# A change to a kernel

A Trainium2 kernel in raw Bass. Each change is traced through the code before it is run; then its result is given, and at the end why.

## The inputs

From the reference program:

~~~python
kernel_name = 'mk_adj_ffn_d2_adj_r2_b71f40'
~~~

The reference program's inputs, by name, type and shape:

~~~text
x: float32 [32, 256, 128]
adj: float32 [32, 256, 256]
L0_gnn_w_se: float32 [3, 128]
L0_gnn_b_se: float32 [3]
L0_gnn_conv1_w: float32 [128, 128, 1]
L0_gnn_bn1_g: float32 [128]
L0_gnn_bn1_b: float32 [128]
L0_gnn_bn1_m: float32 [128]
L0_gnn_bn1_v: float32 [128]
L0_gnn_conv2_w: float32 [128, 128, 17]
L0_gnn_bn2_g: float32 [128]
L0_gnn_bn2_b: float32 [128]
L0_gnn_bn2_m: float32 [128]
L0_gnn_bn2_v: float32 [128]
L0_gnn_w_msg: float32 [128, 128]
L0_gnn_b_msg: float32 [128]
L0_gnn_w_ih: float32 [384, 256]
L0_gnn_b_ih: float32 [384]
L0_gnn_w_hh: float32 [384, 128]
L0_gnn_b_hh: float32 [384]
L0_ffn_W_in: float32 [128, 644]
L0_ffn_conv_w: float32 [384, 4]
L0_ffn_conv_b: float32 [384]
L0_ffn_dt_bias: float32 [4]
L0_ffn_A_log: float32 [4]
L0_ffn_D: float32 [4]
L0_ffn_norm_w: float32 [256]
L0_ffn_W_out: float32 [256, 128]
L0_ffn_W_lin: float32 [128, 128]
L0_ffn_b_lin: float32 [128]
L1_gnn_weight: float32 [128, 128]
L1_gnn_bias: float32 [128]
L1_ffn_router_w: float32 [8, 128]
L1_ffn_w1: float32 [8, 341, 128]
L1_ffn_w2: float32 [8, 128, 341]
L1_ffn_w3: float32 [8, 341, 128]
~~~

## The kernel

This version passes the check below. Parts that the changes do not touch are left out, as marked.

~~~python
from contextlib import ExitStack
import concourse.bass as bass
from concourse import mybir
F32 = mybir.dt.float32
F32R = mybir.dt.float32r
ACT = mybir.ActivationFunctionType
ALU = mybir.AluOpType
AX = mybir.AxisListType
P = 128
BS = 32
N = 256
T = 4
G = 2
S = T * P
STEPS = BS * N // S
NT = STEPS * T
EPS = 1e-5
class Step:
    def __init__(self, u, p, steps=STEPS, mod=2):
# ... lines 20 to 23 left out
    def live(self):
        return not isinstance(self.t, int) or 0 <= self.t < self.steps
def run_steps(eng, body, lags, steps=STEPS, mod=2):
# ... lines 27 to 34 left out
def need(eng, sem, count):
    if isinstance(count, int) and count <= 0:
        return
    eng.wait_ge(sem, count)
# ... lines 39 to 87 left out
def gnn_phase(nc, x_dram, adjT_dram, adj_dram, w, X, norm, eye):
    TAPS = 17
    EVEN, ODD = (TAPS + 1) // 2, TAPS // 2
    PAD = TAPS // 2
    M = N // 2
# ... lines 93 to 97 left out
    with ExitStack() as ctx:
# ... lines 99 to 116 left out
        adjT = sb("adjT", [P, 2, G, 2, N])
        adj = sb("adj", [P, 2, T, N])
        summed = sb("summed", [P, 2, N])
# ... lines 120 to 127 left out
        h1f = sb("h1f", [P, 2, G, MP])
        h1 = pair("h1", [P, 2, G, MP])
        hsf = sb("hsf", [P, G, MS])
        hs = pair("hs", [P, G, MS])
        Bo = sb("Bo", [P, G, M])
        even, odd = sb("even", [P, G, M]), sb("odd", [P, G, M])
# ... lines 134 to 142 left out
        E = sb("E", [P, G, 2, N])
        Am = sb("Am", [P, G, 2, N])
        A = pair("A", [P, G, 2, N])
# ... lines 146 to 158 left out
        p_sum, p_Bo = (p_conv2[:, k * G * M:(k + 1) * G * M].rearrange("p (g m) -> p g m", g=G) for k in range(2))
# ... lines 160 to 164 left out
        p_dist = ph.psum("p_dist", [P, G, 2, N])
        p_Ae = p_dist[:, 1].rearrange("p a n -> p (a n)")[:, 0:G * ME].rearrange("p (g m) -> p g m", g=G)
# ... lines 167 to 193 left out
        back_done, x_updated = sem("back_done"), sem("x_updated")
# ... lines 195 to 201 left out
        def _(sp):
            def body(s):
                if s.live():
# ... lines 205 to 211 left out
                    sp.dma_start(adjT[:, s.p], adjT_dram[bass.ts(s.t, G)].rearrange("g (a m) n -> m g a n", m=P)).then_inc(adj_in[s.p], 16)
                    hold(sp, deg_done, T * (s.t - 1))
                    sp.dma_start(adj[:, s.p], adj_dram[bass.ts(s.t, G)].rearrange("g (a n) m -> n (g a) m", n=P)).then_inc(rows_in[s.p], 16)
# ... lines 215 to 218 left out
        def _(pool):
# ... lines 220 to 225 left out
            def body(s):
# ... lines 227 to 230 left out
                if isinstance(s.t, int) and s.t == 0:
# ... lines 232 to 250 left out
                    taps = stages[CONV2][:].rearrange("p (k d) -> p k d", k=TAPS)
                    sums = tap_sums[:].rearrange("p (k d) -> p k d", k=EVEN)
                    pool.tensor_tensor(sums[:, 0:ODD], taps[:, 0:2 * ODD:2], taps[:, 1:2 * ODD:2], ALU.add).then_inc(sums_ready, 1)
                    pool.tensor_copy(sums[:, ODD], taps[:, 2 * ODD]).then_inc(sums_ready, 1)
# ... lines 255 to 273 left out
        def _(act):
# ... lines 275 to 283 left out
            def body(s):
# ... lines 285 to 299 left out
                if b.live():
                    act.wait_ge(v_ready, 2 * (b.t + 1))
                    need(act, n_done, b.t)
                    act.activation(xcf[:], v[:], ACT.Relu, bias=scales[:, 3:4]).then_inc(xc_hi_f, 1)
                    act.activation(xc.hi[:], v[:], ACT.Relu, bias=scales[:, 3:4]).then_inc(xc_hi_f, 1)
                if b.live():
                    act.wait_ge(ghn_done, b.t + 1)
                    need(act, rg_ready, b.t)
                    act.activation(gh[:], p_n[:], ACT.Identity, bias=scales[:, 6:7], scale=0.5).then_inc(gh_ready, 1)
                if s.live():
                    act.wait_ge(lr_done, s.t + 1)
                    need(act, q_ready, s.t)
                    act.activation(t1[:], p_lr[0:64, :], ACT.Identity, bias=lr_cols[:, 0:1]).then_inc(t1_ready, 1)
# ... lines 313 to 317 left out
                    p1 = p_conv1[:].rearrange("p (g m e) -> p e g m", g=G, e=2)
                    for h in (h1f, h1.hi):
                        act.activation(h[:, :, :, INNER], p1, ACT.Relu, bias=scales[:, 2:3], scale=scales[:, 0:1]).then_inc(h1_hi_f, 1)
# ... lines 321 to 344 left out
                if b.live():
                    act.wait_ge(r_done, b.t + 1)
                    need(act, rg_ready, b.t)
                    act.activation(tr[:], p_r[:], ACT.Tanh, bias=scales[:, 4:5], scale=0.5).then_inc(tr_ready, 1)
                    act.wait_ge(z_done, b.t + 1)
                    need(act, g_ready, b.t)
                    act.activation(tz[:], p_z[:], ACT.Tanh, bias=scales[:, 5:6], scale=0.5).then_inc(tz_ready, 1)
                    act.wait_ge(u_ready, b.t + 1)
                    need(act, hT_ready, b.t)
                    act.activation(tn[:], n_arg[:], ACT.Tanh, bias=vecs[:, B_IH + 2:B_IH + 3]).then_inc(tn_ready, 1)
# ... lines 355 to 364 left out
        def _(dve):
            def body(s):
# ... lines 367 to 395 left out
                if b.live():
# ... lines 397 to 403 left out
                    v4, x4 = (r.rearrange("p (g m e) -> p e g m", g=G, e=2) for r in (v[:], xf[:, b.p]))
# ... lines 405 to 422 left out
                if c.live():
                    dve.wait_ge(back_done, c.t + 1)
                    xt = X[:, bass.ts(c.t, T), :].rearrange("p t d -> p (t d)")
                    dve.tensor_tensor(xt, xt, p_back, ALU.add).then_inc(x_updated, 1)
                if a.live():
# ... lines 428 to 433 left out
                    bb = b_msg[:].rearrange("p (a d) -> p a d", a=1).broadcast_to([P, T, P])
# ... lines 435 to 456 left out
                if b.live():
# ... lines 458 to 460 left out
                    if c.live():
                        dve.wait_ge(x_updated, c.t + 1)
                        need(dve, next_norm, c.t)
                    dve.scalar_tensor_tensor(out=v[:], in0=tr[:], scalar=1.0, in1=gh[:], op0=ALU.add, op1=ALU.mult).then_inc(rg_ready, 1)
                if c.live():
                    if not b.live():
                        dve.wait_ge(x_updated, c.t + 1)
# ... lines 468 to 486 left out
        def _(pe):
            pe.wait_ge(eye_in, 16)
            def body(s):
                b, c = s.back(1), s.back(2)
                first = isinstance(b.t, int) and b.t == 0
                def distances(q):
                    pe.wait_ge(right_ready, q.t + 1)
                    need(pe, x_updated, q.t - 1)
                    need(pe, v_ready, 2 * q.t)
                    for g in range(G):
                        for a in range(2):
                            m0 = g * N + a * P
                            last = pe.matmul(p_dist[:, g, a, :], left[L0:L0 + KD, m0:m0 + P], right[:, g * N:(g + 1) * N], start=True, stop=True)
# ... lines 500 to 525 left out
                if b.live():
# ... lines 527 to 529 left out
                    for g in range(G):
                        for a in range(2):
                            last = product(pe, p_nmp[:, g * N:(g + 1) * N], msg[:, 2 * g + a, :], A[:, g, a, :], a == 0, a == 1)
# ... lines 533 to 560 left out
                    last.then_inc(msg_done, 1)
                if b.live():
                    pe.wait_ge(xc_split, b.t + 1)
                    pe.wait_ge(nmp_split, b.t + 1)
                    for k, (bank, done) in enumerate(((p_r, r_done), (p_z, z_done), (p_n, n_done))):
                        if bank is p_n:
                            pe.wait_ge(gh_ready, b.t + 1)
                        product(pe, bank[:], w_ih[:, k * P:(k + 1) * P], xc[:, :], bank is p_n, False)
                        product(pe, bank[:], w_ih[:, (3 + k) * P:(4 + k) * P], nm[:, :], False, True).then_inc(done, 1)
                if s.live() and not (isinstance(s.t, int) and s.t == 0):
                    distances(s)
            run_steps(pe, body, 2)
HEADS = 4
HD = 64
DI = HEADS * HD
DS = 64
XBC = DI + 2 * DS
TAPS = 4
DT, NEG_CUM = 0, 1
def mamba_weights(nc, ctx, w):
    shapes = {
        "w_in": ([P, DI + XBC], w["W_in_zx"]),
        "w_outT": ([P, DI], w["W_outT"]),
        "w_lin": ([P, P], w["W_lin"]),
        "vecs": ([P, 3 * TAPS + 3 + 2], w["mamba_vecs"]),
        "D": ([P, 2], w["D"]),
        "never": ([P, P], w["never"]),
        "b_lin": ([P, P], spread(w["b_lin"])),
    }
    return {name: (ctx.enter_context(nc.sbuf_tensor("m_" + name, shape, F32)), src) for name, (shape, src) in shapes.items()}
def mamba_phase(nc, w, next_weights, X, XT, table, norm, inv, cum_dram, eye):
    SILU, DEC, W_LAG, Y_LAG, GATED, OUT = 1, 1, 2, 2, 3, 4
    NB = 3 * P
    SEQ_ROWS = P - HEADS
    with ExitStack() as ctx:
        ph = Phase(nc, ctx, "m_")
        sb, sem = ph.sb, ph.sem
        w_in, w_outT, w_lin, vecs, D, never, b_lin = (next_weights[name][0] for name in ("w_in", "w_outT", "w_lin", "vecs", "D", "never", "b_lin"))
        w_dt = sb("w_dt", [P, SEQ_ROWS + P])
        per_row = sb("per_row", [P, 2])
        A_pos = sb("A_pos", [P, 1])
        ones_row = sb("ones_row", [P, N])
        dt_, dA, cum_ = (sb(s, [P, N]) for s in ("dt", "dA", "cum_rows"))
        w_out = sb("w_out", [P, 2, P])
        minus_half, ones, eps = sb("minus_half", [P, T]), sb("ones", [P, 1]), sb("eps", [P, 1])
        cum = sb("cum", [P, 2, HEADS, S])
        late = sb("late", [P, 2, HEADS, G, P])
        c_ = sb("c", [P, 2, 3, G, N])
        xs = sb("xs", [P, 3, 2, S])
        zs = sb("zs", [P, 3, 2, S])
        Bt, Ct = sb("Bt", [DS, 2, S]), sb("Ct", [DS, 2, S])
        xdt = sb("xdt", [P, 2, T, DI])
        dec = sb("dec", [P, G, HEADS, NB])
        W = sb("W", [P, 2, G, HEADS, NB])
        skip = sb("skip", [P, 2, P])
        y2 = sb("y2", [P, 2, 2, S])
        sq = sb("sq", [P, 2, S])
        sqs = sb("sqs", [P, S])
        ms, rs = sb("ms", [P, 2, T]), sb("rs", [P, 2, T])
        stats = sb("stats", [P, T, 6])
        xn = y2[:].rearrange("p a k s -> p (a k s)")[:, 0:3 * S].rearrange("p (b t d) -> p b t d", b=3, t=T)
        logs, rough, vr, vrr = (sqs[:, k * P:(k + 1) * P].rearrange("p (k t) -> p k t", k=2) for k in range(4))
        absu, e_, l_, u_ = (sq[:, k // 2, k % 2 * N:(k % 2 + 1) * N] for k in range(4))
        p_x = ph.psum("p_x", [P, 3, S])
        p_zY = ph.psum("p_zY", [P, 2, S])
        p_hG = ph.psum("p_hG", [P, 2, S])
        p_o = ph.psum("p_o", [P, S])
        p_xh = p_hG[:].rearrange("p a b -> p (a b)").rearrange("p (t d) -> p t d", t=T)
        p_ss = p_zY[:, 0, 0:T]
        p_xT = [p_hG[:, 0], p_hG[:, 1], p_zY[:, 0]]
        p_w2 = p_zY[:, 1, 0:2 * P].rearrange("p (k d) -> p k d", k=2)
        p_dt = p_o[:, 0:N]
        p_turned = [bank.rearrange("p (c d) -> p c d", c=2) for bank in (p_hG[:, 0, 0:N], p_o[:, N:2 * N])]
        names = ("cleared rows_in next_loaded eps_ready ones_ready logs_done rough_done chain inv_ready xn_ready xT_done XT_ready dt_done A_ready "
                 "abs_ready e_ready l_ready u_ready dt_ready dA_ready cum_ready turned_done table_ready written "
                 "consts w2_done w2_ready x_done first_tap taps z_done zs_ready xs_ready B_ready C_ready xh_done xdt_ready G_done "
                 "masked first_late dec_ready W_ready Y_done y2_ready sq_ready sqs_ready ss_done ms_ready rs_ready out_done biased x_updated skip_ready stats_done mv_done")
        q = {s: sem(s) for s in names.split()}
        cum_in = [sem(f"cum_in{p}") for p in range(2)]
        block = ctx.enter_context(nc.Block())
# ... lines 641 to 646 stand in the diff
            sp.wait_ge(q["cleared"], 1)
            sp.dma_start(w_dt[:, SEQ_ROWS:P], w["W_dt"]).then_inc(q["rows_in"], 16)
            for dst, src in next_weights.values():
                sp.dma_start(dst[:], src).then_inc(q["next_loaded"], 16)
            sp.wait_ge(q["cum_ready"], 1)
            sp.dma_start(cum_dram.rearrange("h (j l) -> j h l", l=N), cum_[:]).then_inc(q["written"], 16)
            sp.wait_ge(q["next_loaded"], 16 * len(next_weights))
            sp.wait_ge(q["written"], 16)
            for s in range(STEPS):
                need(sp, q["dec_ready"], 16 * (s - 1))
                sp.dma_start(cum[:, s % 2], cum_dram[:, s * S:(s + 1) * S].partition_broadcast(P)).then_inc(cum_in[s % 2], 16)
        @block.gpsimd
        def _(pool):
            pool.memset(eps[:], EPS).then_inc(q["eps_ready"], 1)
            pool.memset(w_dt[:], 0.0).then_inc(q["cleared"], 1)
            pool.memset(ones_row[:], 1.0).then_inc(q["ones_ready"], 1)
            pool.memset(minus_half[:], -0.5).then_inc(q["consts"], 1)
            pool.memset(ones[:], 1.0).then_inc(q["consts"], 1)
            pool.wait_ge(q["consts"], 2)
            pool.wait_ge(q["next_loaded"], 16 * len(next_weights))
            pool.wait_ge(q["xn_ready"], NT)
            bb = b_lin[:].rearrange("p (a d) -> p a d", a=1).broadcast_to([P, 2, P])
            for i in range(END):
                s, o = i, i - OUT
                if live(o):
                    pool.wait_ge(q["sq_ready"], o + 1)
                    need(pool, q["ss_done"], o)
                    pool.tensor_tensor(sqs[:], sq[:, 0], sq[:, 1], ALU.add).then_inc(q["sqs_ready"], 1)
                if live(s):
                    pool.wait_ge(cum_in[s % 2], 16 * (s // 2 + 1))
                    rows = cum[:, s % 2].rearrange("p h (g b l) -> p h g b l", g=G, b=2)
                    for b in range(2 if s else 1):
                        out = rows[:, :, :, b] if b == 0 else late[:, s % 2]
                        pool.tensor_tensor(out, rows[:, :, :, b], never[:].rearrange("p (a b l) -> p a b l", a=1, b=1).broadcast_to([P, HEADS, G, P]), ALU.add).then_inc(q["masked"], 1)
                    for half in range(2):
                        xt = X[:, s * T + 2 * half:s * T + 2 * half + 2, :]
                        pool.tensor_tensor(xt, xt, bb, ALU.add).then_inc(q["biased"], 1)
                if live(o):
                    need(pool, q["x_updated"], T * (o - 1))
                    pool.wait_ge(q["ms_ready"], o + 1)
                    pool.tensor_tensor(rs[:, o % 2], ms[:, o % 2], minus_half[:], ALU.pow).then_inc(q["rs_ready"], 1)
        @block.scalar
        def _(act):
            act.preload_act_table_set("natural_log_exp_and_others")
            act.wait_ge(q["eps_ready"], 1)
            act.activation(logs[:], norm[:, 0:3:2], ACT.Ln, bias=eps[:, 0:1]).then_inc(q["logs_done"], 1)
            act.wait_ge(q["logs_done"], 1)
            act.activation(rough[:], logs[:], ACT.Exp, scale=-0.5).then_inc(q["rough_done"], 1)
            act.wait_ge(q["rows_in"], 16 * 2)
            act.activation(A_pos[:], per_row[:, 1:2], ACT.Exp).then_inc(q["A_ready"], 1)
            def first_taps(s):
                for k in range(3):
                    act.wait_ge(q["x_done"], 3 * s + k + 1)
                    last_tap = k * TAPS + TAPS - 1
                    act.activation(c_[:, s % 2, k], p_x[:, k].rearrange("p (g n) -> p g n", g=G), ACT.Identity, scale=vecs[:, last_tap:last_tap + 1],
                                   bias=vecs[:, 3 * TAPS + k:3 * TAPS + k + 1]).then_inc(q["first_tap"], 1)
            for s in range(STEPS):
                act.wait_ge(q["xT_done"], s + 1)
                act.activation(XT[:, s * S:(s + 1) * S], p_xT[s % 3], ACT.Copy).then_inc(q["XT_ready"], 1)
            act.wait_ge(q["dt_done"], 1)
            act.activation(absu[:], p_dt, ACT.Abs, bias=per_row[:, 0:1]).then_inc(q["abs_ready"], 1)
            act.wait_ge(q["abs_ready"], 1)
            act.activation(e_[:], absu[:], ACT.Exp, scale=-1.0).then_inc(q["e_ready"], 1)
            act.wait_ge(q["e_ready"], 1)
            act.activation(l_[:], e_[:], ACT.Ln, bias=1.0).then_inc(q["l_ready"], 1)
            act.wait_ge(q["next_loaded"], 16 * len(next_weights))
            first_taps(0)
            act.wait_ge(q["w2_done"], 1)
            for k in range(2):
                act.activation(w_out[:, k, :], p_w2[:, k], ACT.Copy, scale=vecs[:, 15 + k:16 + k]).then_inc(q["w2_ready"], 1)
            pieces = table[:].rearrange("p (j c) k h -> p k c j h", c=2)
            act.wait_ge(q["turned_done"], 1)
            for c in range(2):
                act.activation(pieces[:, DT, c], p_turned[DT][:, c].rearrange("p (j h) -> p j h", h=HEADS), ACT.Copy).then_inc(q["table_ready"], 1)
            act.preload_act_table(ACT.Silu)
            for i in range(END):
                s, d, y, o = i, i - DEC, i - GATED, i - OUT
                if live(d):
                    cc = c_[:, d % 2].rearrange("p k g n -> p k (g n)")
                    act.wait_ge(q["taps"], 9 * (d + 1))
                    need(act, q["Y_done"], d - 2)
                    need(act, q["xh_done"], d - 2)
                    act.activation(xs[:, d % 3], cc[:, 0:2], ACT.Silu).then_inc(q["xs_ready"], 1)
                    need(act, q["G_done"], d - 1)
                    act.activation(Bt[:, d % 2], cc[0:DS, 2], ACT.Silu).then_inc(q["B_ready"], 1)
                    act.activation(Ct[:, d % 2], cc[DS:P, 2], ACT.Silu).then_inc(q["C_ready"], 1)
                if live(s):
                    need(act, q["C_ready"], s - 1)
                    if s:
                        first_taps(s)
# ... lines 737 to 746 stand in the diff
                        act.activation(pieces[:, NEG_CUM, c], p_turned[NEG_CUM][:, c].rearrange("p (j h) -> p j h", h=HEADS), ACT.Copy, scale=-1.0).then_inc(q["table_ready"], 1)
                if live(d):
                    act.wait_ge(q["table_ready"], 4)
                    act.wait_ge(q["masked"], 2 * d + 1)
                    act.wait_ge(q["first_late"], 1)
                    need(act, q["W_ready"], 2 * d)
                    for g in range(G):
                        for h in range(HEADS):
                            rows = cum[:, d % 2, h, g * N:(g + 1) * N], late[:, d % 2, h, g]
# ... lines 756 to 762 stand in the diff
        @block.vector
        def _(dve):
            dve.wait_ge(q["eps_ready"], 1)
            dve.wait_ge(q["rough_done"], 1)
            dve.scalar_tensor_tensor(out=vr[:], in0=norm[:, 0:3:2], scalar=EPS, in1=rough[:], op0=ALU.add, op1=ALU.mult).then_inc(q["chain"], 1)
            dve.wait_ge(q["chain"], 1)
            dve.scalar_tensor_tensor(out=vrr[:], in0=vr[:], scalar=-0.5, in1=rough[:], op0=ALU.mult, op1=ALU.mult).then_inc(q["chain"], 1)
            dve.wait_ge(q["chain"], 2)
            dve.scalar_tensor_tensor(out=inv[:], in0=vrr[:], scalar=1.5, in1=rough[:], op0=ALU.add, op1=ALU.mult).then_inc(q["inv_ready"], 1)
            dve.wait_ge(q["inv_ready"], 1)
            for s in range(STEPS):
                need(dve, q["xT_done"], s - 2)
                for j in range(T):
                    t = s * T + j
                    dve.tensor_scalar(xn[:, s % 3, j, :], X[:, t, :], norm[:, 1, t:t + 1], inv[:, 1, t:t + 1], ALU.subtract, ALU.mult).then_inc(q["xn_ready"], 1)
            def later_taps(s):
                for tap in range(TAPS - 1):
                    shift = TAPS - 1 - tap
                    for k in range(3):
                        if tap == 0:
                            dve.wait_ge(q["first_tap"], 3 * s + k + 1)
                        else:
                            dve.wait_ge(q["taps"], 9 * s + 3 * (tap - 1) + k + 1)
                        out = c_[:, s % 2, k, :, shift:]
                        x = p_x[:, k].rearrange("p (g n) -> p g n", g=G)[:, :, 0:N - shift]
                        dve.scalar_tensor_tensor(out=out, in0=x, scalar=vecs[:, k * TAPS + tap:k * TAPS + tap + 1], in1=out, op0=ALU.mult, op1=ALU.add).then_inc(q["taps"], 1)
            dve.wait_ge(q["next_loaded"], 16 * len(next_weights))
            for k in range(2):
                dve.tensor_scalar(skip[:, k], eye[:], D[:, k:k + 1], None, ALU.mult).then_inc(q["skip_ready"], 1)
            dve.wait_ge(q["abs_ready"], 1)
            dve.tensor_scalar(u_[:], p_dt, per_row[:, 0:1], 0.0, ALU.add, ALU.max).then_inc(q["u_ready"], 1)
            dve.wait_ge(q["u_ready"], 1)
            dve.wait_ge(q["l_ready"], 1)
            dve.tensor_tensor(dt_[:], u_[:], l_[:], ALU.add).then_inc(q["dt_ready"], 1)
            dve.wait_ge(q["dt_ready"], 1)
            dve.wait_ge(q["A_ready"], 1)
            dve.tensor_scalar(dA[:], dt_[:], A_pos[:, 0:1], -1.0, ALU.mult, ALU.mult).then_inc(q["dA_ready"], 1)
            dve.wait_ge(q["dA_ready"], 1)
# ... lines 801 to 821 stand in the diff
                    need(dve, q["Y_done"], d - 1)
                    dt = table[:, d * T:(d + 1) * T, DT].rearrange("p t (h a) -> p t h a", a=1).broadcast_to([P, T, HEADS, HD])
                    dve.tensor_tensor(xdt[:, d % 2].rearrange("p t (h e) -> p t h e", h=HEADS), p_xh.rearrange("p t (h e) -> p t h e", h=HEADS), dt, ALU.mult).then_inc(q["xdt_ready"], 1)
                if d == 0:
                    dve.wait_ge(cum_in[0], 16)
                    rows = cum[:, 0].rearrange("p h (g b l) -> p h g b l", g=G, b=2)
                    dve.tensor_tensor(late[:, 0], rows[:, :, :, 1], never[:].rearrange("p (a b l) -> p a b l", a=1, b=1).broadcast_to([P, HEADS, G, P]), ALU.add).then_inc(q["first_late"], 1)
                if live(s) and s:
                    later_taps(s)
                if live(o):
                    dve.wait_ge(q["rs_ready"], o + 1)
                    dve.wait_ge(q["biased"], 2 * (o + 1))
# ... lines 834 to 840 stand in the diff
                        dve.bn_stats(stats[:, j], X[:, o * T + j, :]).then_inc(q["stats_done"], 1)
                    for j in range(T):
                        dve.wait_ge(q["stats_done"], o * T + j + 1)
                        dve.bn_aggr(norm[:, 1:3, o * T + j], stats[:, j]).then_inc(q["mv_done"], 1)
        @block.tensor
        def _(pe):
            def x_product(s):
                xT = XT[:, s * S:(s + 1) * S]
                for k in range(3):
                    pe.matmul(p_x[:, k], w_in[:, DI + k * P:DI + (k + 1) * P], xT, start=True, stop=True).then_inc(q["x_done"], 1)
            for i in range(STEPS + 1):
                s, b = i, i - 1
                if live(s):
                    pe.wait_ge(q["xn_ready"], T * (s + 1))
                    need(pe, q["XT_ready"], s - 2)
                    for j in range(T):
                        last = pe.transpose(p_xT[s % 3][:, j * P:(j + 1) * P], xn[:, s % 3, j, :], eye[:])
                    last.then_inc(q["xT_done"], 1)
                if live(b):
                    if b == 0:
                        pe.wait_ge(q["rows_in"], 16 * 2)
                    pe.wait_ge(q["XT_ready"], b + 1)
                    for g in range(G):
                        j = b * G + g
                        last = pe.matmul(p_dt, w_dt[:, SEQ_ROWS - HEADS * j:SEQ_ROWS - HEADS * j + P], XT[:, j * N:(j + 1) * N], start=j == 0, stop=j == BS - 1)
            last.then_inc(q["dt_done"], 1)
            pe.wait_ge(q["next_loaded"], 16 * len(next_weights))
            x_product(0)
            for k in range(2):
                last = pe.matmul(p_w2[:, k], w_outT[:, k * P:(k + 1) * P], w_lin[:], start=True, stop=True)
            last.then_inc(q["w2_done"], 1)
            pe.wait_ge(q["w2_ready"], 2)
            pe.wait_ge(q["XT_ready"], STEPS)
            for k in range(2):
                last = pe.matmul(p_zY[:, k], w_in[:, k * P:(k + 1) * P], XT[:, 0:S], start=True, stop=True)
            last.then_inc(q["z_done"], 1)
            def turn(src, k):
# ... lines 878 to 883 stand in the diff
            for i in range(END):
                s, d, v, o = i, i - DEC, i - Y_LAG, i - OUT
                if live(s) and s:
                    xT = XT[:, s * S:(s + 1) * S]
                    need(pe, q["taps"], 9 * s)
                    need(pe, q["first_tap"], 3 * s)
                    x_product(s)
                    if s == 1:
                        pe.wait_ge(q["cum_ready"], 1)
                        turn(cum_, NEG_CUM)
                    need(pe, q["zs_ready"], s)
                    need(pe, q["y2_ready"], s - 2)
                    for k in range(2):
# ... lines 897 to 914 stand in the diff
                    need(pe, q["W_ready"], 2 * d)
                    pe.wait_ge(q["xs_ready"], d + 1)
                    for j in range(T):
                        for k in range(2):
                            last = pe.transpose(p_xh[:, j, k * P:(k + 1) * P], xs[:, d % 3, k, j * P:(j + 1) * P], eye[:])
                    last.then_inc(q["xh_done"], 1)
# ... lines 921 to 927 stand in the diff
                    pe.wait_ge(q["xs_ready"], v + 1)
                    pe.wait_ge(q["skip_ready"], 2)
                    for g in range(G):
                        for h in range(HEADS):
                            k, p0 = h // 2, h % 2 * HD
                            hs = slice(h * HD, (h + 1) * HD)
                            l0 = g * N
                            pe.matmul(p_zY[p0:p0 + HD, k, l0:l0 + N], skip[:, k, p0:p0 + HD], xs[:, v % 3, k, l0:l0 + N], start=True, stop=False)
# ... lines 936 to 950 stand in the diff
TOPK = 2
H = 341
HP = H + 1
CH = [(0, P), (P, P), (2 * P, H - 2 * P)]
PASS = NT + EX
RUN = PASS - 1
SLOTS = TOPK * RUN
REGION = PASS * P
QUAD = 4
SPARE = PASS - NT
ROWS = EX * REGION + SPARE * P
NOWHERE = 1 << 20
RES, XN, ROW = 0, P + 4, 2 * P + 4
HOME, GATE = (P, P + 2), (P + 1, P + 3)
def expert_weights(nc, ctx):
    def pair(name, shape):
        return Pair(*(ctx.enter_context(nc.sbuf_tensor(f"{name}_{part}", shape, F32R)) for part in ("hi", "lo")))
    w2 = ctx.enter_context(nc.sbuf_tensor("w2", [P, len(CH), EX, P], F32))
    return pair("w1", [P, EX, HP]), pair("w3", [P, EX, HP]), w2
def dispatch_phase(nc, w, X, norm, dinv, rows, source, words, filled, pad_at, nothing, experts, adjT_dram, sorted_dram, eye):
    ADJ = 5
    XS, AGG, OUT = 0, 1, 2
    NORM2 = OUT + 1
    TURN2, COPY2, LOG, TAKE = OUT + 2, OUT + 3, OUT + 3, OUT + 4
    GROUP = 2
    TG = GROUP * T
    PICK, DEST = TAKE, TAKE + 1
    KE = TOPK * EX
    END = STEPS + DEST + 1
    w1, w3, w2 = experts
    with ExitStack() as ctx:
        ph = Phase(nc, ctx, "c_")
        sb, sem = ph.sb, ph.sem
        weight, bias = sb("weight", [P, P]), sb("bias", [P, P])
        router, rev = sb("router", [P, EX]), sb("rev", [P, EX])
        before, ones = sb("before", [P, P]), sb("ones", [P, P])
        slot_no = sb("slot_no", [P, PASS])
        bases = sb("bases", [P, KE])
        restart = sb("restart", [P, KE, TG + 1])
        token_i = sb("token_i", [P, NT], I32)
        dest = sb("dest", [P, TOPK, NT], I32)
        adjT = sb("adjT", [P, ADJ, G, 2, N])
        logs1, rough1, vr1, vrr1, inv1, scale1, shift1 = (sb(s, [P, NT]) for s in ("logs1", "rough1", "vr1", "vrr1", "inv1", "scale1", "shift1"))
        stats2 = sb("stats2", [P, 2, T, 6])
        mv = sb("mv", [P, 2, T, 2])
        logs, rough = sb("logs", [P, T]), sb("rough", [P, T])
        vr, vrr = sb("vr", [P, T]), sb("vrr", [P, T])
        scale, shift = sb("scale", [P, 2, T]), sb("shift", [P, 2, T])
        eps = sb("eps", [P, 1])
        xs = sb("xs", [P, 2, T, P])
        aggT = sb("aggT", [P, 2, S])
        xT2 = sb("xT2", [P, 2, S])
        full = [P, TG, EX]
        logits = sb("logits", [P, 2, TG, EX])
        gap, gap2, pick, ex = (sb(s, full) for s in ("gap", "gap2", "pick", "ex"))
        m1, m2, f1, f2, z, den, gate, e2 = (sb(s, [P, TG]) for s in ("m1", "m2", "f1", "f2", "z", "den", "gate", "e2"))
        hot = sb("hot", [P, 2, KE, TG + 1])
        upto = sb("upto", [P, 2, KE, TG + 1])
        where = sb("where", [P, KE, TG])
        dest_f = sb("dest_f", [P, TOPK, TG])
        count, tiles, ends = sb("count", [P, TOPK, EX]), sb("tiles", [P, TOPK, EX]), sb("ends", [P, TOPK, EX])
        tiles_i = sb("tiles_i", [P, TOPK, EX], I32)
        past, part = sb("past", [P, PASS, EX]), sb("part", [P, PASS, EX])
        exp_f, first = sb("exp_f", [P, PASS]), sb("first", [P, PASS])
        p_agg = [ph.psum(f"p_agg{p}", [P, S]) for p in range(2)]
        p_out = [ph.psum(f"p_out{p}", [P, S]) for p in range(2)]
        p_xT2 = ph.psum("p_xT2", [P, S])
        p_log = ph.psum("p_log", [P, T, EX])
        p_rank = ph.psum("p_rank", [P, KE, TG + 1])
        names = ("w_in bias_in picks_in early cleared bases_in carried logs1_done rough1_done norm1_ready stats2_done mv2_done logs_done rough_done "
                 "scale_ready shift_ready xs_ready agg_done aggT_ready out_done biased updated "
                 "xn2_ready xT2_done xT2_ready log_done log_ready chain gaps_ready ex_ready ranked dest_ready gates_ready "
                 "w_hi w_split scattered nothing_ready counted padded tokens_in")
        q = {s: sem(s) for s in names.split()}
        adjT_in = [sem(f"adjT_in{p}") for p in range(ADJ)]
        w_loaded = [sem(f"w_loaded{k}") for k in range(3)]
        block = ctx.enter_context(nc.Block(no_gpsimd_drain=True))
        weights = [(w["w1T"], w1), (w["w3T"], w3)]
        raw = [wk.lo[:, :, 0:H].bitcast(F32) for _, wk in weights]
        W_STEP = (STEPS, STEPS + 1)
        LO_STEP = (STEPS + 3, STEPS + 5)
        def live(s):
            return 0 <= s < STEPS
# ... lines 1034 to 1041 left out
        def _(sp):
            def load(i):
                sp.dma_start(adjT[:, i % ADJ], adjT_dram[i * G:(i + 1) * G].rearrange("g (a m) n -> m g a n", m=P)).then_inc(adjT_in[i % ADJ], 16)
            load(0)
            sp.dma_start(bias[:], spread(w["gcn_b"])).then_inc(q["bias_in"], 16)
# ... lines 1047 to 1053 left out
            for i in range(2, STEPS):
# ... lines 1055 to 1062 left out
            blank = nothing[:].rearrange("p (a d) -> p a d", a=1).broadcast_to([P, SPARE, ROW])
# ... lines 1064 to 1070 left out
        def _(pool):
            pool.memset(ones[:], 1.0).then_inc(q["early"], 1)
            pool.memset(eps[:], EPS).then_inc(q["early"], 1)
# ... lines 1074 to 1081 left out
            bb = bias[:].rearrange("p (a d) -> p a d", a=1).broadcast_to([P, T, P])
            for i in range(END + 1):
                for s in range(2 * i, min(2 * i + 2, STEPS)):
# ... lines 1085 to 1104 left out
        def _(act):
            act.preload_act_table_set("natural_log_exp_and_others")
            act.wait_ge(q["early"], 2)
            act.activation(logs1[:], norm[:, 2], ACT.Ln, bias=eps[:, 0:1]).then_inc(q["logs1_done"], 1)
            act.wait_ge(q["logs1_done"], 1)
            act.activation(rough1[:], logs1[:], ACT.Exp, scale=-0.5).then_inc(q["rough1_done"], 1)
            for i in range(END):
                s, a, c, e, f = i - XS, i - AGG, i - NORM2, i - COPY2, i - TAKE
                if live(c):
                    act.wait_ge(q["mv2_done"], T * (c + 1))
                    need(act, q["rough_done"], c)
                    act.activation(logs[:], mv[:, c % 2, :, 1], ACT.Ln, bias=eps[:, 0:1]).then_inc(q["logs_done"], 1)
                    act.wait_ge(q["logs_done"], c + 1)
                    need(act, q["scale_ready"], c)
                    act.activation(rough[:], logs[:], ACT.Exp, scale=-0.5).then_inc(q["rough_done"], 1)
# ... lines 1120 to 1128 left out
                if live(s):
                    need(act, q["agg_done"], s - 1)
                    act.wait_ge(q["norm1_ready"], 2)
                    for j in range(T):
                        t = s * T + j
                        act.activation(xs[:, s % 2, j], X[:, t], ACT.Identity, bias=shift1[:, t:t + 1], scale=scale1[:, t:t + 1]).then_inc(q["xs_ready"], 1)
# ... lines 1135 to 1139 left out
                if live(a):
                    need(act, q["out_done"], a - 1)
                    act.wait_ge(q["agg_done"], a + 1)
                    act.activation(aggT[:, a % 2], p_agg[a % 2][:], ACT.Copy).then_inc(q["aggT_ready"], 1)
                if live(c):
                    act.wait_ge(q["shift_ready"], c + 1)
                    for j in range(T):
                        t = c * T + j
                        act.activation(rows[:, t, XN:XN + P], rows[:, t, RES:RES + P], ACT.Identity, bias=shift[:, c % 2, j:j + 1], scale=scale[:, c % 2, j:j + 1]).then_inc(q["xn2_ready"], 1)
# ... lines 1149 to 1158 left out
        def _(dve):
# ... lines 1160 to 1164 left out
            def wide(v):
                return v.rearrange("p (t a) -> p t a", a=1).broadcast_to(full)
            revw = rev[:].rearrange("p (a e) -> p a e", a=1).broadcast_to(full)
# ... lines 1168 to 1174 left out
            for i in range(END):
                u, c = i - OUT, i - NORM2
                if live(c):
# ... lines 1178 to 1181 left out
                    dve.scalar_tensor_tensor(out=scale[:, c % 2], in0=vrr[:], scalar=1.5, in1=rough[:], op0=ALU.add, op1=ALU.mult).then_inc(q["scale_ready"], 1)
                    dve.wait_ge(q["scale_ready"], c + 1)
                    dve.scalar_tensor_tensor(out=shift[:, c % 2], in0=mv[:, c % 2, :, 0], scalar=-1.0, in1=scale[:, c % 2], op0=ALU.mult, op1=ALU.mult).then_inc(q["shift_ready"], 1)
                if live(u):
                    dve.wait_ge(q["biased"], u + 1)
                    dve.wait_ge(q["out_done"], u + 1)
# ... lines 1188 to 1231 left out
                if n is not None and half == GROUP - 1:
# ... lines 1233 to 1238 left out
                    then(dve.reciprocal(gate[:], den[:]))
                    dve.tensor_copy(rows[:, tt, GATE[0]], gate[:]).then_inc(q["gates_ready"], 1)
                    dve.tensor_tensor(rows[:, tt, GATE[1]], gate[:], e2[:], ALU.mult).then_inc(q["gates_ready"], 1)
# ... lines 1242 to 1252 left out
            for k in range(TOPK):
                then(dve.tensor_tensor_scan(out=ends[:, k], data0=ones[:, 0:EX], data1=tiles[:, k], initial=0.0, op0=ALU.mult, op1=ALU.add))
            then(dve.tensor_copy(filled[:], ends[:, 0, EX - 1:EX]))
            by_slot = [P, PASS, EX]
            def per_expert(v):
                return v.rearrange("p (a e) -> p a e", a=1).broadcast_to(by_slot)
            for k in range(TOPK):
                then(dve.tensor_tensor(past[:], slot_no[:].rearrange("p (s a) -> p s a", a=1).broadcast_to(by_slot), per_expert(ends[:, k]), ALU.is_ge))
# ... lines 1261 to 1272 left out
        def _(pe):
            pe.wait_ge(q["early"], 1)
            for i in range(END):
                o, a, e, f = i - OUT, i - AGG, i - TURN2, i - LOG
                if live(o):
# ... lines 1278 to 1283 left out
                    last.then_inc(q["out_done"], 1)
                if live(a):
# ... lines 1286 to 1288 left out
                    for g in range(G):
                        for h in range(2):
                            last = pe.matmul(p_agg[a % 2][:, g * N:(g + 1) * N], xs[:, a % 2, 2 * g + h], adjT[:, a % ADJ, g, h], start=h == 0, stop=h == 1)
# ... lines 1292 to 1299 left out
                if n is not None and half == GROUP - 1:
                    need(pe, q["dest_ready"], 2 * n)
                    pe.wait_ge(q["carried"], n + 1)
                    pe.matmul(p_rank[:].rearrange("p a b -> p (a b)"), ones[:], upto[:, n % 2].rearrange("p a b -> p (a b)"), start=True, stop=False)
# ... lines 1304 to 1310 left out
def expert_phase(nc, source, words, filled, pad_at, nothing, experts, sorted_dram, out_dram, eye):
# ... lines 1312 to 1315 left out
    with ExitStack() as ctx:
# ... lines 1317 to 1331 left out
        def live(t):
            return 0 <= t < TICKS and t % (RUN + DRAIN) < RUN
# ... lines 1334 to 1418 left out
        def _(pe):
# ... lines 1420 to 1426 left out
            for i in range(-TURN, TICKS + DOWN):
                a, c, d = i + TURN, i - TURN_G, i - DOWN
                if live(i):
# ... lines 1430 to 1432 left out
                    for bank, wk, done in ((p_h1, w1, "h1_done"), (p_h3, w3, "h3_done")):
                        rhs = Pair(wk.hi[:].rearrange("p e h -> p (e h)"), wk.lo[:].rearrange("p e h -> p (e h)"))[:, bass.ts(e, HP)]
                        product(pe, bank[i % 2][:, 0:HP], xT[:, i % D3], rhs, True, True).then_inc(q[done], 1)
# ... lines 1436 to 1456 left out
def build(nc, ins, out_dram, scratch):
    with ExitStack() as ctx:
        X = ctx.enter_context(nc.sbuf_tensor("x_tokens", [P, NT, P], F32))
# ... lines 1460 to 1464 left out
        with ExitStack() as table_ctx:
            XT = table_ctx.enter_context(nc.sbuf_tensor("xT_all", [P, NT * P], F32))
            table = table_ctx.enter_context(nc.sbuf_tensor("table", [P, NT, 2, HEADS], F32))
# ... lines 1468 to 1470 left out
        nothing = ctx.enter_context(nc.sbuf_tensor("nothing", [P, ROW], F32))
# ... lines 1472 to 1479 left out
def kernel(x, adj, L0_gnn_w_se, L0_gnn_b_se, L0_gnn_conv1_w, L0_gnn_bn1_g, L0_gnn_bn1_b, L0_gnn_bn1_m, L0_gnn_bn1_v,
# ... lines 1481 to 1492 left out
    for copy, (left_low, right_low) in enumerate(((0.0, 0.0), (0.0, -1.0), (-1.0, 0.0))):
        for base, low, forms in ((0, left_low, (("s", 0.0, 2.0), ("s", -1.0, 0.0), ("one", 0.0, -1.0))),
                                 (32, right_low, (("s", 0.0, 1.0), ("one", 0.0, 1.0), ("s", 1.0, 0.0)))):
            for form, (of, slope, offset) in enumerate(forms):
                rows = slice(base + 9 * copy + 3 * form, base + 9 * copy + 3 * form + 3)
                lr_const[rows] = np.stack([b_se if of == "s" else np.ones(3), *(np.full(3, v) for v in (slope, offset, low))], axis=1)
                w_lr[:, rows] = w_seT if of == "s" else 0.0
    arrays = {
# ... lines 1501 to 1512 left out
        "rev8": np.arange(EX, 0, -1, dtype=np.float32), "before": np.triu(np.ones((P, P), np.float32), 1),
# ... lines 1514 to 1517 left out
        "W_in_zx": lay(np.asarray(L0_ffn_W_in)[:, :DI + XBC]), "W_dt": lay(np.asarray(L0_ffn_W_in)[:, DI + XBC:]),
# ... lines 1519 to 1522 left out
        "never": np.where(np.triu(np.ones((P, P))) > 0, 0.0, -1.0e30).astype(np.float32),
# ... lines 1524 to 1526 left out
    out = nc.dram_tensor("out", (BS, N, P), F32, kind="ExternalOutput").ap()
    scratch = {"cum": nc.dram_tensor("cum_scratch", (HEADS, BS * N), F32, kind="Internal").ap(),
# ... lines 1529 to 1533 left out
~~~

## The check

Each version is built for the chip and then run in the instruction-level simulator with its race detector on. The run must end, and the outputs must be finite and agree with the reference within bounds. A version can fail by a data race, a semaphore race, a deadlock, NaN or inf, wrong values, a read of memory that it has not written, or a refusal by the build. The simulator fills memory that was never written with NaN and refuses most reads of bytes that still belong to an earlier tile. The race detector takes semaphore waits and drains, with what follows from them, as order. Queue order serves between TensorE's matmuls and transposes, except in the row-tile case below; on another engine it does not order a compute instruction's write after an earlier compute instruction's read, whatever the distance. It also counts as data races, when nothing orders them, two engines on one PSUM bank and 32-partition quadrant, reads included; two matmuls from different row tiles of one tiling mode into one bank and quadrant; and two Pool instructions in which different Q7 cores both read or both write the same 16 partitions, the cores being counted from each operand's start partition. A wait on an engine's compute instruction covers its earlier compute instructions. Most reads of SBUF or PSUM bytes last written under another tensor's name are refused, padding included.

## Change 1, to the kernel above

~~~diff
--- before.py
+++ after.py
@@ -641,6 +641,11 @@
         END = STEPS + OUT
         def live(s):
             return 0 <= s < STEPS
+        LAST = STEPS - 1
+        def out_of(o):
+            return p_x[:, 2] if o == LAST - 1 else p_o
+        def sums_of(o):
+            return p_x[:, 1, NB:NB + T] if o > LAST - OUT + 1 else p_ss
         @block.sync
         def _(sp):
             sp.dma_start(per_row[:], w["dt_rows"]).then_inc(q["rows_in"], 16)
@@ -737,10 +742,14 @@
                     act.wait_ge(q["z_done"], s + 1)
                     need(act, q["y2_ready"], s - 2)
                     act.activation(zs[:, s % 3], p_zY[:], ACT.Silu).then_inc(q["zs_ready"], 1)
+                if live(y) and not live(s):
+                    need(act, q["sqs_ready"], y)
+                    act.wait_ge(q["y2_ready"], y + 1)
+                    act.activation(sq[:], y2[:, y % 2], ACT.Square).then_inc(q["sq_ready"], 1)
                 if live(o):
                     act.wait_ge(q["ss_done"], o + 1)
                     need(act, q["rs_ready"], o - 1)
-                    act.activation(ms[:, o % 2], p_ss, ACT.Identity, scale=1.0 / DI, bias=eps[:, 0:1]).then_inc(q["ms_ready"], 1)
+                    act.activation(ms[:, o % 2], sums_of(o), ACT.Identity, scale=1.0 / DI, bias=eps[:, 0:1]).then_inc(q["ms_ready"], 1)
                 if d == 0:
                     act.wait_ge(q["turned_done"], 2)
                     for c in range(2):
@@ -756,7 +765,7 @@
                             for lo, hi, b in ((0, N, 0), (N, NB, 1)):
                                 act.activation(dec[:, g, h, lo:hi], rows[b], ACT.Exp,
                                                bias=table[:, d * T + 2 * g + b, NEG_CUM, h:h + 1]).then_inc(q["dec_ready"], 1)
-                if live(y):
+                if live(y) and live(s):
                     need(act, q["sqs_ready"], y)
                     act.wait_ge(q["y2_ready"], y + 1)
                     act.activation(sq[:], y2[:, y % 2], ACT.Square).then_inc(q["sq_ready"], 1)
@@ -801,21 +810,25 @@
             dve.wait_ge(q["ones_ready"], 1)
             dve.tensor_tensor_scan(out=cum_[:], data0=ones_row[:], data1=dA[:], initial=0.0, op0=ALU.mult, op1=ALU.add).then_inc(q["cum_ready"], 1)
             later_taps(0)
+            def gate(y):
+                dve.wait_ge(q["Y_done"], y + 1)
+                dve.wait_ge(q["zs_ready"], y + 1)
+                need(dve, q["out_done"], y - 1)
+                need(dve, q["sq_ready"], y - 1)
+                dve.tensor_tensor(y2[:, y % 2], p_zY[:], zs[:, y % 3], ALU.mult).then_inc(q["y2_ready"], 1)
             for i in range(END):
                 s, d, v, y, o = i, i - DEC, i - W_LAG, i - GATED, i - OUT
-                if live(y):
-                    dve.wait_ge(q["Y_done"], y + 1)
-                    dve.wait_ge(q["zs_ready"], y + 1)
-                    need(dve, q["out_done"], y - 1)
-                    need(dve, q["sq_ready"], y - 1)
-                    dve.tensor_tensor(y2[:, y % 2], p_zY[:], zs[:, y % 3], ALU.mult).then_inc(q["y2_ready"], 1)
+                if live(y) and v != LAST:
+                    gate(y)
                 if live(v):
-                    dve.wait_ge(q["dec_ready"], 16 * (v + 1))
                     dve.wait_ge(q["G_done"], v + 1)
                     need(dve, q["Y_done"], v - 1)
                     for g in range(G):
-                        gm = p_hG[:, g, 0:NB].rearrange("p (a n) -> p a n", a=1).broadcast_to([P, HEADS, NB])
+                        dve.wait_ge(q["dec_ready"], 16 * v + 8 * (g + 1) if v == LAST else 16 * (v + 1))
+                        gm = (p_x if v == LAST else p_hG)[:, g, 0:NB].rearrange("p (a n) -> p a n", a=1).broadcast_to([P, HEADS, NB])
                         dve.tensor_tensor(W[:, v % 2, g], dec[:, g], gm, ALU.mult).then_inc(q["W_ready"], 1)
+                if v == LAST:
+                    gate(y)
                 if live(d):
                     dve.wait_ge(q["table_ready"], 2)
                     dve.wait_ge(q["xh_done"], d + 1)
@@ -834,7 +847,7 @@
                     dve.wait_ge(q["out_done"], o + 1)
                     for j in range(T):
                         xt = X[:, o * T + j, :]
-                        dve.scalar_tensor_tensor(out=xt, in0=p_o[:, j * P:(j + 1) * P], scalar=rs[:, o % 2, j:j + 1], in1=xt,
+                        dve.scalar_tensor_tensor(out=xt, in0=out_of(o)[:, j * P:(j + 1) * P], scalar=rs[:, o % 2, j:j + 1], in1=xt,
                                                  op0=ALU.mult, op1=ALU.add).then_inc(q["x_updated"], 1)
                     for j in range(T):
                         dve.wait_ge(q["x_updated"], o * T + j + 1)
@@ -878,6 +891,14 @@
                 for c in range(2):
                     last = pe.transpose(p_turned[k][:, c], src[:, c * P:(c + 1) * P], eye[:])
                 last.then_inc(q["turned_done"], 1)
+            def state_products(d, bank):
+                pe.wait_ge(q["B_ready"], d + 1)
+                pe.wait_ge(q["C_ready"], d + 1)
+                for g in range(G):
+                    l0 = g * N
+                    pe.matmul(bank[:, g, 0:N], Bt[:, d % 2, l0:l0 + P], Ct[:, d % 2, l0:l0 + N], start=True, stop=True)
+                    last = pe.matmul(bank[:, g, N:NB], Bt[:, d % 2, l0 + P:l0 + N], Ct[:, d % 2, l0 + P:l0 + N], start=True, stop=True)
+                last.then_inc(q["G_done"], 1)
             pe.wait_ge(q["dt_ready"], 1)
             turn(dt_, DT)
             pe.wait_ge(q["consts"], 2)
@@ -897,18 +918,27 @@
                         last = pe.matmul(p_zY[:, k], w_in[:, k * P:(k + 1) * P], xT, start=True, stop=True)
                     last.then_inc(q["z_done"], 1)
                 if live(o):
-                    need(pe, q["x_updated"], T * o)
+                    if o < LAST - 1:
+                        need(pe, q["x_updated"], T * o)
+                    elif o == LAST:
+                        pe.wait_ge(q["x_updated"], T * (LAST - 1))
                     pe.wait_ge(q["y2_ready"], o + 1)
                     for j in range(T):
                         for k in range(2):
-                            last = pe.matmul(p_o[:, j * P:(j + 1) * P], y2[:, o % 2, k, j * P:(j + 1) * P], w_out[:, k, :], start=k == 0, stop=k == 1)
+                            last = pe.matmul(out_of(o)[:, j * P:(j + 1) * P], y2[:, o % 2, k, j * P:(j + 1) * P], w_out[:, k, :], start=k == 0, stop=k == 1)
                     last.then_inc(q["out_done"], 1)
-                    pe.wait_ge(q["zs_ready"], min(s + 1, STEPS))
-                    need(pe, q["y2_ready"], min(s - 2, STEPS))
+                    if o <= LAST - OUT + 1:
+                        pe.wait_ge(q["zs_ready"], min(s + 1, STEPS))
+                        need(pe, q["y2_ready"], min(s - 2, STEPS))
+                    else:
+                        pe.wait_ge(q["ms_ready"], o)
                     pe.wait_ge(q["sqs_ready"], o + 1)
                     for j in range(T):
-                        last = pe.matmul(p_ss[:, j:j + 1], sqs[:, j * P:(j + 1) * P], ones[:], start=True, stop=True)
+                        last = pe.matmul(sums_of(o)[:, j:j + 1], sqs[:, j * P:(j + 1) * P], ones[:], start=True, stop=True)
                     last.then_inc(q["ss_done"], 1)
+                if d == LAST:
+                    pe.wait_ge(q["taps"], 9 * STEPS)
+                    state_products(d, p_x)
                 if live(d):
                     if d == 0:
                         pe.wait_ge(q["table_ready"], 2)
@@ -921,7 +951,7 @@
                 if live(v):
                     pe.wait_ge(q["zs_ready"], min(s + 1, STEPS))
                     need(pe, q["y2_ready"], v)
-                    if live(o):
+                    if live(o) and v < LAST:
                         pe.wait_ge(q["ms_ready"], o + 1)
                     pe.wait_ge(q["W_ready"], 2 * (v + 1))
                     pe.wait_ge(q["xdt_ready"], v + 1)
@@ -936,15 +966,9 @@
                             pe.matmul(p_zY[p0:p0 + HD, k, l0:l0 + N], xdt[:, v % 2, 2 * g, hs], W[:, v % 2, g, h, 0:N], start=False, stop=False)
                             last = pe.matmul(p_zY[p0:p0 + HD, k, l0 + P:l0 + N], xdt[:, v % 2, 2 * g + 1, hs], W[:, v % 2, g, h, N:NB], start=False, stop=True)
                     last.then_inc(q["Y_done"], 1)
-                if live(d):
+                if live(d) and d < LAST:
                     pe.wait_ge(q["xdt_ready"], d + 1)
-                    pe.wait_ge(q["B_ready"], d + 1)
-                    pe.wait_ge(q["C_ready"], d + 1)
-                    for g in range(G):
-                        l0 = g * N
-                        pe.matmul(p_hG[:, g, 0:N], Bt[:, d % 2, l0:l0 + P], Ct[:, d % 2, l0:l0 + N], start=True, stop=True)
-                        last = pe.matmul(p_hG[:, g, N:NB], Bt[:, d % 2, l0 + P:l0 + N], Ct[:, d % 2, l0 + P:l0 + N], start=True, stop=True)
-                    last.then_inc(q["G_done"], 1)
+                    state_products(d, p_hG)
 BF16 = mybir.dt.bfloat16
 I32 = mybir.dt.int32
 EX = 8
~~~

### Trace

1. Hunks. Constants: STEPS = 32·256/512 = 16, END = 20, LAST = 15, NB = 384, T = 4.
- H1: `out_of(14)` = `p_x[:, 2]`, else `p_o`. `sums_of(o)` = `p_x[:, 1, 384:388]` for o > 12, else `p_ss`.
- H2: ACT squares y = 13, 14, 15 (i = 16..18) before the `ms` step; `ms` reads `sums_of(o)`.
- H3: the late Square stays only for live(s).
- H4: DVE `gate(y)` moves behind W at v = 15; W(15) reads `p_x[:, g, 0:384]` with split `dec_ready` waits.
- H5: the DVE update reads `out_of(o)`.
- H6: `state_products(d, bank)` factored out.
- H7: PE drops the `x_updated` wait at o = 14, lowers it to 56 at o = 15; for o > 12 the sums wait on `ms_ready >= o`; G(15) goes to `p_x` at i = 16.
- H8: Y(15) loses `ms_ready >= o+1`.
- H9: G to `p_hG` only for d < 15.

2. Banks. `p_x` is [P, 3, 512] fp32, 2 KiB per index: banks x0, x1, x2 over all quadrants. G(15) writes x0 and x1, columns 0:384. Sums 13..15 sit in x1, columns 384:388. The Trainium skill, PSUM — Partial Sum Buffer, states that two engines on one bank and quadrant collide even at disjoint columns and even read against read. So x1 has three users to order: PE (G15, sums), DVE (W(15), g = 1), ACT (`ms`).

3. Tail indices. i=16: d=15, v=14, y=13, o=12. i=17: v=15, y=14, o=13. i=18: y=15, o=14. i=19: o=15.

4. G(15) into x0, x1 at PE i=16. Last old readers: `first_taps(15)` and `later_taps(15)`. `pe.wait_ge(q["taps"], 144)` covers DVE's nine taps; the tap 0 instructions waited `first_tap >= 45+k+1`, up to 48, which covers ACT. `B_ready`, `C_ready >= 16` come from ACT i=16's first block, whose `need(G_done, 14)` was met long before. Closed.

5. `G_done` count. G(14) at the end of PE i=15 makes 15, G(15) at i=16 makes 16. DVE W(14) waits 15, W(15) waits 16. A count of 16 seen by W(14) is harmless, as G(15) is in another tensor. `p_xh(15)` overwrites `p_hG` behind `need(W_ready, 30)`, which covers W(14). One incrementing engine, order kept.

6. W(15) at DVE i=17. g=0 waits `dec_ready >= 248`, g=1 `>= 256`. ACT increments 4 heads × 2 = 8 per g, so 240+8 covers `dec[:, 0]` of d=15. ACT may still be writing `dec[:, 1]`, which is disjoint SBUF. `need(Y_done, 14)` covers Y(13)'s read of `W[:, 1]`. Correct.

7. PE's write of sums(13) into x1 at i=17, against DVE's read of x1 in W(15), g=1, also at i=17. The waits in front of sums(13) are: the s block is dead; `need(x_updated, 52)`; `y2_ready >= 14`; `ms_ready >= 13`; `sqs_ready >= 14`. Does any of these follow W(15)?
- `x_updated` 52 is the fourth update of o=12, DVE i=16, before W(15) in DVE order.
- `y2_ready` 14 is `gate(13)`, the start of DVE i=16.
- `ms_ready` 13 is ms(12), ACT i=16, which now comes after Square(13) and before the `dec` block. It waits `ss_done >= 13`, `rs_ready >= 11`, `y2_ready >= 14`, `sqs_ready >= 13`: none from DVE i=17.
- `sqs_ready` 14 is Pool i=17, waiting `sq_ready >= 14` (Square(13), ACT i=16) and `ss_done >= 13`. Earlier Pool waits: `x_updated >= 44`, `ms_ready >= 13`. None from DVE i=17.
- PE's earlier waits at i=16: `W_ready >= 30` (W(14)), `xdt_ready >= 15`, `y2_ready >= 14`, `zs_ready`, `xs_ready`. `xdt_ready >= 16` is gone with H9 and was DVE i=16 in any case. `W_ready >= 32` comes only at Y(15), after sums(13) in PE order.
Nothing orders W(15) before sums(13).

8. The other direction: is sums(13) ordered before W(15), g=1? DVE's waits: `G_done >= 16` (PE i=16), `Y_done >= 14` (PE i=15), `dec_ready >= 256`. That last comes from ACT i=16's `dec` block, whose chain holds `ss_done >= 13` (sums(12)), `W_ready >= 30`, `masked >= 31` (Pool i=15). DVE i=16 waited `xh_done >= 16`, `out_done >= 13`, `rs_ready >= 13`: all PE i=16 or earlier. `ss_done >= 14` enters nowhere; `gate(14)`, with `Y_done >= 15`, comes after W(15) and is PE i=16 as well. The printed DVE lines for i=17 begin the loop body with this block, so no left-out line intervenes. A TensorE write and a VectorE read of bank x1, all four quadrants, are unordered: a bank conflict by the rule in step 2.

9. ACT's read ms(13) of x1 at i=17. H2 puts Square(14) first, with `y2_ready >= 15` = `gate(14)`, which now follows W(15) on DVE; a wait on that instruction covers the earlier ones. So ACT against DVE on x1 is closed by that line. The same chain does not reach sums(13), which needs only Square(13).

10. Sums(14), (15): `ms_ready >= o` covers ms(o−1), and PE passed `W_ready >= 32` at i=17. Ordered. Each sum matmul has start=True, stop=True; it clears bits only, so G data stays intact.

11. H8. Y(15) writes `p_zY`; ms(13) no longer reads it. ms(12) read `p_ss`, covered by Y(14)'s `ms_ready >= 13`. `need(y2_ready, 15)` covers `gate(14)`. Sums(12) into `p_ss` keeps `y2_ready >= 14`. Closed.

12. Out buffers. out(13) in `p_o` waits 52. out(14) in x2: last readers covered by `taps >= 144`. out(15) in `p_o` waits 56, the end of update(13). DVE reads x2 at i=18 behind `out_done >= 15`; no other engine then touches x2. `gate(15)` keeps `out_done >= 14` for `y2[:, 1]`.

13. Square order. i=15 late: y=12; i=16 early: y=13. Counts stay in order. `need(sqs_ready, 13)` is Pool i=16, needing `sq_ready` 13 and `ss_done` 12, both from i=15.

14. Deadlock? ACT i=16: Square(13) needs `gate(13)` (`Y_done` 14, PE i=15); ms(12) needs sums(12), which PE issues before G(15). ACT i=17: Square(14) needs `gate(14)`, behind W(15), which needs ACT i=16 and PE i=16 only; `sqs_ready` 14 is Pool i=17, independent. PE i=17's Y(15) needs `W_ready` 32 and `y2_ready` 15, both reachable. No cycle.

15. Legality. Matmul outputs stay inside one bank; each DVE instruction has one PSUM tensor input; no new allocation.

16. Weighing. Counts, values and progress hold. The one fault is steps 7 and 8: sums(13) written by PE into `p_x[:, 1]` with no order against DVE's W(15) read of the same bank, unordered on every schedule. The forecast is a data race of the PSUM bank kind, reported at i=17 of the mamba phase.

Verdict before the run: it fails with a data race (chance of passing: 7 in 100).

### Result

The version failed with a data race.

~~~text
PsumBankConflict: PSUM bank conflict (core 0): DVE READ(m_p_x) and the earlier PE WRITE(m_p_x) both use PSUM bank 1, partitions 0-31, and nothing orders them: the earlier instruction is PE instruction #3253 and engine DVE is only synchronized with PE instructions through #3218.
Prior Instruction I-5713 :  PE Matmult out=[dt.float32@m_p_x_set+898:[[1536, 128], [1, 1]]] in=[dt.float32@m_ones_set:[[1, 128], [1, 1]], dt.float32@m_sqs_set+256:[[512, 128], [1, 128]]] start_tensor_calc=True stop_tensor_calc=True tile_size=(128, 128) tile_position=(0, 0) 
Current Instruction I-4371 : DVE TensorTensor wait:S[m_dec_ready]>=256 out=[dt.float32@m_W_set+4608:[[6144, 128], [1, 1536]]] in=[dt.float32@m_dec_set+1536:[[3072, 128], [1, 1536]], dt.float32@m_p_x_set+512:[[1536, 128], [0, 4], [1, 384]]] op=AluOpType.mult  update:S[m_W_ready]++1
~~~

## Trying a fix

Steps 7 and 8 found this: I-5713 is a matmul of sums(13) into `m_p_x` bank 1, I-4371 is W(15), g = 1, behind `m_dec_ready` >= 256. The sums need `W_ready` >= 32 first; the wait belongs in the branch that leaves `p_ss`.

~~~diff
--- before.py
+++ after.py
@@ -933,4 +933,5 @@
                     else:
                         pe.wait_ge(q["ms_ready"], o)
+                        pe.wait_ge(q["W_ready"], 2 * STEPS)
                     pe.wait_ge(q["sqs_ready"], o + 1)
                     for j in range(T):
~~~

Both W(15) instructions now finish before PE writes sums(13), and ms(13) follows through `ss_done` >= 14. The new risk is a deadlock, but W(15) needs only PE and ACT work of i = 16 and DVE's earlier work, and PE takes the same count at Y(15) anyway. The count 32 is the final one. A second, hidden fault in the tail remains possible, though the bank and buffer orders there hold on a recount. Chance of passing: 91 in 100.

The patched version passed the check.

The pass confirms that waiting for the second W(15) count removes the conflict and brings no deadlock in the simulator; the patched version was not run on a chip. The patch cures the fault: PE's write now follows DVE's read. It gives up the overlap of sums(13) with W(15) and keeps the rest of the change. For o = 14 and 15 the added wait orders nothing new, since PE has already passed that count at Y(15).

## Why change 1 failed

The deciding rule is the check's, and the Trainium skill, PSUM — Partial Sum Buffer, states it too: two engines on one bank and quadrant collide, whichever columns they use. Before the change every sums step went to `p_ss`, and W read G from `p_hG`, which PE overwrote only behind `W_ready`. By that page, an overlap on a chip raises `PSUM_COLLISION` and mostly gives the reader wrong data.

The trace in hindsight. The forecast was right. Steps 7 and 8 decided it, testing both directions between sums(13) and W(15), g = 1.

Step 8 lists `rs_ready >= 13` under "all PE i=16 or earlier", which is inexact: Pool increments it at i = 16, behind ms(12) and sums(12), so the bound on PE's work stands. Step 2 took `p_x` to start on a bank boundary, which rests on `ph.psum`, whose code is not printed; the message agrees by naming bank 1. The patched version's pass supports steps 11 to 14 in the simulator only.

To carry over. When a change borrows spare columns of a PSUM tensor, work out the bank and the 32-partition quadrants of each new slice. For every two accesses by different engines that share a bank and a quadrant, find a chain of waits that orders them, in one direction or the other. Disjoint columns give no protection.
